# Three-deep ring of token records filled in place, with per-slot scatter semaphores and unrolled group loops on GpSimd, TensorE and VectorE

A Trainium2 kernel in raw Bass, reviewed for correctness before it was run.

## The reference

~~~python
import numpy as np
import jax
import jax.numpy as jnp
def _softmax(x, axis=-1):
    return jax.nn.softmax(x, axis=axis)
def _gelu(x):
    return jax.nn.gelu(x, approximate=True)
def _silu(x):
    return jax.nn.silu(x)
def _sigmoid(x):
    return jax.nn.sigmoid(x)
def _layernorm(x, axis=-1, eps=1e-05):
    m = jnp.mean(x, axis=axis, keepdims=True)
    v = jnp.var(x, axis=axis, keepdims=True)
    return (x - m) / jnp.sqrt(v + eps)
def _scatter_add(tgt, idx, src, axis=0):
    return tgt.at[idx].add(src)
def _segment_sum(src, seg, n):
    return jax.ops.segment_sum(src, seg, n)
kernel_name = 'mk_adaln_d1_jaxref_r8_0cb672'
def setup_inputs(seed: int=0):
    np.random.seed(seed)
    _w = jnp.asarray
    def _L0_attn_setup():
        import jax, jax.numpy as jnp
        import numpy as np
        HEADS = 8
        BLOCK = 32
        key = jax.random.key(seed)
        ks = jax.random.split(key, 4)
        b, n, d, f = (4, 512, 128, 128)
        x = jax.random.normal(ks[0], (b, n, d), dtype=jnp.float32)
        w_qkv = jax.random.normal(ks[1], (3 * d, d), dtype=jnp.float32) * d ** (-0.5)
        w_out = jax.random.normal(ks[2], (d, d), dtype=jnp.float32) * d ** (-0.5)
        b_out = jnp.zeros((d,), dtype=jnp.float32)
        proj = jax.random.normal(ks[3], (HEADS, d // HEADS, f), dtype=jnp.float32) * (d // HEADS) ** (-0.5)
        return {'x': x, 'w_qkv': w_qkv, 'w_out': w_out, 'b_out': b_out, 'proj': proj}
    _L0_attn_in = _L0_attn_setup()
    def _L0_ffn_setup():
        import jax, jax.numpy as jnp
        import numpy as np
        E, D, F, GATE_DIM = (8, 128, 512, 16)
        B, T = (2, 256)
        key = jax.random.key(seed)
        ks = jax.random.split(key, 7)
        s = 0.02
        return {'hidden_states': jax.random.normal(ks[0], (B, T, D), dtype=jnp.float32), 'w_red': jax.random.normal(ks[1], (D, GATE_DIM), dtype=jnp.float32) * s, 'wg': jax.random.normal(ks[2], (E, GATE_DIM), dtype=jnp.float32), 'w1': jax.random.normal(ks[3], (E, D, F), dtype=jnp.float32) * s, 'b1': jax.random.normal(ks[4], (E, F), dtype=jnp.float32) * s, 'w2': jax.random.normal(ks[5], (E, F, D), dtype=jnp.float32) * s, 'b2': jax.random.normal(ks[6], (E, D), dtype=jnp.float32) * s}
    _L0_ffn_in = _L0_ffn_setup()
    _L0_c = _w((lambda *s: np.random.randn(*s).astype(np.float32) * 0.05)(4, 128))
    _L0_wmod = _w((lambda *s: np.random.randn(*s).astype(np.float32) * 0.05)(128, 6 * 128) * 128 ** (-0.5))
    _d = {'L0_attn_x': _L0_attn_in['x'], 'L0_attn_w_qkv': _L0_attn_in['w_qkv'], 'L0_attn_w_out': _L0_attn_in['w_out'], 'L0_attn_b_out': _L0_attn_in['b_out'], 'L0_attn_proj': _L0_attn_in['proj'], 'L0_ffn_w_red': _L0_ffn_in['w_red'], 'L0_ffn_wg': _L0_ffn_in['wg'], 'L0_ffn_w1': _L0_ffn_in['w1'], 'L0_ffn_b1': _L0_ffn_in['b1'], 'L0_ffn_w2': _L0_ffn_in['w2'], 'L0_ffn_b2': _L0_ffn_in['b2'], 'L0_c': _L0_c, 'L0_wmod': _L0_wmod}
    _x0 = _d['L0_attn_x']
    _d['L0_attn_x'] = jax.random.normal(jax.random.fold_in(jax.random.key(seed), 1), (4, 1024, 128), dtype=_x0.dtype)
    del _x0
    return _d
def reference(L0_attn_x, L0_attn_w_qkv, L0_attn_w_out, L0_attn_b_out, L0_attn_proj, L0_ffn_w_red, L0_ffn_wg, L0_ffn_w1, L0_ffn_b1, L0_ffn_w2, L0_ffn_b2, L0_c, L0_wmod):
    def _L0_attn_ref(x, w_qkv, w_out, b_out, proj):
        import jax, jax.numpy as jnp
        import numpy as np
        HEADS = 8
        BLOCK = 32
        b, n, d = x.shape
        h = HEADS
        hd = d // h
        nb = n // BLOCK
        qkv = x @ w_qkv.T
        q, k, v = jnp.split(qkv, 3, axis=-1)
        def to_blocks(t):
            return t.reshape(b, n, h, hd).transpose(0, 2, 1, 3).reshape(b, h, nb, BLOCK, hd)
        q, k, v = (to_blocks(q), to_blocks(k), to_blocks(v))
        qp = jax.nn.elu(jnp.einsum('bhcsd,hdf->bhcsf', q, proj)) + 1.0
        kp = jax.nn.elu(jnp.einsum('bhcsd,hdf->bhcsf', k, proj)) + 1.0
        kv = jnp.einsum('bhcsf,bhcsd->bhcfd', kp, v)
        num = jnp.einsum('bhcsf,bhcfd->bhcsd', qp, kv)
        ksum = kp.sum(axis=3)
        z = 1.0 / (jnp.einsum('bhcsf,bhcf->bhcs', qp, ksum) + 1e-08)
        out = num * z[..., None]
        out = out.reshape(b, h, n, hd).transpose(0, 2, 1, 3).reshape(b, n, d)
        return out @ w_out.T + b_out
    def _L0_ffn_ref(hidden_states, w_red, wg, w1, b1, w2, b2):
        import jax, jax.numpy as jnp
        import numpy as np
        E, D, F, GATE_DIM = (8, 128, 512, 16)
        B, T = (2, 256)
        b, t, c = hidden_states.shape
        x = hidden_states.reshape(-1, c)
        red = x @ w_red
        wg_n = wg / jnp.maximum(jnp.linalg.norm(wg, axis=1, keepdims=True), 0.0001)
        logits = red @ wg_n.T
        gates = jax.nn.softmax(logits, axis=1)
        idx = jnp.argmax(gates, axis=1)
        scores = jnp.take_along_axis(gates, idx[:, None], axis=1)
        h = jax.nn.gelu(jnp.einsum('td,edf->etf', x, w1) + b1[:, None, :], approximate=False)
        y = jnp.einsum('etf,efd->etd', h, w2) + b2[:, None, :]
        out = jnp.take_along_axis(y, idx[None, :, None], axis=0)[0]
        out = out * scores
        return out.reshape(b, t, c)
    x = L0_attn_x
    mod = (_silu(L0_c) @ L0_wmod).reshape(L0_c.shape[0], 6, 1, -1)
    sa, ca, ga, sb, cb, gb = (mod[:, 0], mod[:, 1], mod[:, 2], mod[:, 3], mod[:, 4], mod[:, 5])
    ga = (2 * (ga >= 0) - 1) * jnp.maximum(jnp.abs(ga), 0.25)
    gb = (2 * (gb >= 0) - 1) * jnp.maximum(jnp.abs(gb), 0.25)
    h = _layernorm(x, axis=-1) * (1 + ca) + sa
    x = x + ga * _L0_attn_ref(h, L0_attn_w_qkv, L0_attn_w_out, L0_attn_b_out, L0_attn_proj)
    h = _layernorm(x, axis=-1) * (1 + cb) + sb
    x = x + gb * _L0_ffn_ref(h, L0_ffn_w_red, L0_ffn_wg, L0_ffn_w1, L0_ffn_b1, L0_ffn_w2, L0_ffn_b2)
    return x
_drawn_inputs = setup_inputs
def setup_inputs(seed=0):
    import zlib
    import numpy as np
    out = dict(_drawn_inputs(seed))
    spreads = {'L0_attn_b_out': (0.0, 0.341)}
    factors = {'L0_attn_proj': 8.0,
     'L0_ffn_w_red': 8.0,
     'L0_ffn_wg': 8.0,
     'L0_ffn_w1': 8.0,
     'L0_ffn_b1': 8.0,
     'L0_ffn_w2': 8.0,
     'L0_ffn_b2': 23.641}
    for name, (base, spread) in spreads.items():
        noise = np.random.default_rng([zlib.crc32(name.encode()), seed]).standard_normal(out[name].shape)
        drawn = base * np.exp(spread * noise) if base else spread * noise
        out[name] = jnp.asarray(drawn.astype(out[name].dtype))
    for name, factor in factors.items():
        out[name] = (out[name] * factor).astype(out[name].dtype)
    return out
~~~

## The kernel before

This version passed the check below.

Parts that the change does not touch are left out, as marked.

~~~python
from contextlib import ExitStack
import concourse.bass as bass
from concourse import mybir
P = 128
ALU = mybir.AluOpType
ACT = mybir.ActivationFunctionType
AX = mybir.AxisListType
F32 = mybir.dt.float32
F32R = mybir.dt.float32r
BF16 = mybir.dt.bfloat16
I32 = mybir.dt.int32
EPS = 1e-5
def adaln_kernel(nc, x, w_qkv, w_out, b_out, proj, w_red, wg, w1, b1_t, w2, b2, c_cols, wmod, out):
    B, N, D = x.shape
    H, HD, FEAT = proj.shape
    E, _, F = w1.shape
    GD = w_red.shape[1]
    T = B * N
    NT = T // P
    TG = 4
    GT = TG * P
    NG = T // GT
    GB_ = N // GT
    BLK = 32
    NC = P // BLK
    VW = HD + 1
    HH = H // 2
    FC = F // P
    REGION = T + P
    DUMMY = E * REGION
    SLOTS = NT + E - 1
    RING = 6
    WHOLE = SLOTS // RING * RING
    HEAD = RING - 1
    BODY = HEAD + (SLOTS - 1 - HEAD) // RING * RING
    R = 3 * D + 1
    assert D == P and FEAT == P and H * HD == P and HH == NC and 2 * HD == BLK
    xf = x.rearrange("b n d -> (b n) d")
    of = out.rearrange("b n d -> (b n) d")
    sorted_rows = nc.dram_tensor("sorted_rows", [DUMMY + P, R], F32, kind="Internal").ap()
    ctx = ExitStack()
    with ctx:
        def sb(name, shape, dt=F32):
            return ctx.enter_context(nc.sbuf_tensor(name, shape, dt))
        def sem(name):
            return ctx.enter_context(nc.semaphore(name))
# ... lines 47 to 55 left out
        wo_g = sb("wo_g", [P, B, P])
        bout_bc = sb("bout_bc", [P, D])
        wmod_sb = sb("wmod_sb", [P, 6 * D])
        cT = sb("cT", [P, B])
        ecT = sb("ecT", [P, B])
        siluT = sb("siluT", [P, B])
        silu_bc = sb("silu_bc", [P, B, P])
        modT = sb("modT", [P, 2, NG])
        mod_bc = sb("mod_bc", [P, B, 4, D])
        signs = sb("signs", [P, B, 2, D])
        mags = sb("mags", [P, B, 2, D])
        wred_sb = sb("wred_sb", [P, GD])
        wredT = sb("wredT", [GD, P])
        wg_sb = sb("wg_sb", [E, GD])
        wg_sq = sb("wg_sq", [E, GD])
        wg_n = sb("wg_n", [E, 4])
        wg_u = sb("wg_u", [E, GD])
        wgT = sb("wgT", [GD, E])
        w_gate = sb("w_gate", [P, E])
        w1b2 = sb("w1b2", [P, E * (F + D)])
# ... lines 76 to 96 left out
        ebuf = sb("ebuf", [P, 2, 2, GT])
        phi = sb("phi", [P, 4, 2, GT])
        a_sb = sb("a_sb", [P, 2, HH, TG, BLK])
        vbd = sb("vbd", [P, TG, H, NC, VW])
        den = sb("den", [P, TG * NC])
        rden = sb("rden", [P, TG * NC])
        o_sb = sb("o_sb", [P, TG * NC, 2, HD])
        oT = sb("oT", [P, TG, P])
        xb = sb("xb", [P, TG, D])
        x2 = sb("x2", [P, TG, D])
        ln2_st = sb("ln2_st", [P, TG, 6])
        ln2_mv = sb("ln2_mv", [P, TG, 2])
        ln2_rs = sb("ln2_rs", [P, TG])
        h2 = sb("h2", [P, TG, D])
        h2m = sb("h2m", [P, TG, D])
        h2T = sb("h2T", [P, TG, P])
        top = sb("top", [P, TG])
        lgd = sb("lgd", [P, TG, E])
        lge = sb("lge", [P, TG, E])
        lgs = sb("lgs", [P, TG])
        score = sb("score", [P, TG])
        cand = sb("cand", [P, TG, E])
        cmax = sb("cmax", [P, TG])
        pick = sb("pick", [P, TG, E], BF16)
        carry = sb("carry", [P, E])
        posf = sb("posf", [P, TG, E])
        posr3 = sb("posr3", [P, TG, E])
        posr = sb("posr", [P, TG])
        pos = sb("pos", [P, TG], I32)
        lg_sb = sb("lg_sb", [P, TG, E])
        rec = sb("rec", [P, TG, R])
        rec_last = phi[:, :, :, :].rearrange("p a b n -> p (a b n)")[:, 0:TG * R].rearrange("p (t r) -> p t r", t=TG)
        pos_last = sb("pos_last", [P, TG], I32)
        def is_last(g):
            return isinstance(g, int) and g == NG - 1
        def x2_of(g):
            return rec_last[:, :, D:2 * D] if is_last(g) else x2[:, :, :]
        def h2m_of(g):
            return rec_last[:, :, 0:D] if is_last(g) else h2m[:, :, :]
        cnt = sb("cnt", [P, E])
        full = sb("full", [P, E, NT])
        nt = sb("nt", [P, E])
        endt = sb("endt", [P, 2, E])
        skip = sb("skip", [P, E])
        past = sb("past", [P, SLOTS, E])
        hop = sb("hop", [P, SLOTS, E])
        expf = sb("expf", [P, 2, SLOTS])
        rowf = sb("rowf", [P, 2, SLOTS])
# ... lines 145 to 159 left out
        ps = ctx.enter_context(nc.psum_tensor("ps", [P, 8, 512], F32))
# ... lines 161 to 167 left out
        l_exp = sem("l_exp")
        c_pool = sem("c_pool"); c_dve = sem("c_dve"); c_mix = sem("c_mix"); c_exp = sem("c_exp"); set_silu = sem("set_silu")
        p_mix = sem("p_mix"); p_cols = sem("p_cols"); p_wv = sem("p_wv"); p_rows = sem("p_rows"); p_turn = sem("p_turn"); p_gate = sem("p_gate")
        set_khi = sem("set_khi"); set_mix = sem("set_mix"); set_cols = sem("set_cols"); set_wv = sem("set_wv"); set_rows = sem("set_rows")
        set_mod = sem("set_mod"); c_mod = sem("c_mod"); set_turn = sem("set_turn"); set_gate = sem("set_gate"); set_wg = sem("set_wg")
        set_perm = sem("set_perm"); c_wg = sem("c_wg"); c_wgr = sem("c_wgr"); set_wog = sem("set_wog"); set_bout = sem("set_bout")
        s_x = sem("s_x"); s_a = sem("s_a"); s_av = sem("s_av"); s_y = sem("s_y"); s_xt = sem("s_xt")
        s_v = sem("s_v"); s_h2t = sem("s_h2t"); s_lg = sem("s_lg"); s_rk = sem("s_rk")
        s_exp = sem("s_exp"); s_asb = sem("s_asb"); s_ht = sem("s_ht"); s_h2ts = sem("s_h2ts"); s_ex = sem("s_ex")
        s_neg = sem("s_neg"); s_xb = sem("s_xb"); s_rec = sem("s_rec"); s_gbs = sem("s_gbs"); s_scat = sem("s_scat")
        s_phi = sem("s_phi"); s_ln1 = sem("s_ln1"); s_xn = sem("s_xn"); s_vbd = sem("s_vbd"); s_nrm = sem("s_nrm")
        s_on = sem("s_on"); s_ot = sem("s_ot"); s_x2 = sem("s_x2"); s_ln2 = sem("s_ln2"); s_h2 = sem("s_h2")
        s_rt = sem("s_rt"); s_pick = sem("s_pick"); s_sc = sem("s_sc"); s_lgd = sem("s_lgd"); s_ps = sem("s_ps"); s_pos = sem("s_pos")
        s_hi = sem("s_hi"); s_lo = sem("s_lo"); s_vs = sem("s_vs"); s_nh = sem("s_nh"); s_lgs = sem("s_lgs"); s_ids = sem("s_ids"); s_xc = sem("s_xc"); s_nm = sem("s_nm"); s_gs = sem("s_gs"); s_pr = sem("s_pr"); f_s = sem("f_s"); seq_pool = sem("seq_pool"); seq_dve = sem("seq_dve"); seq_sp = sem("seq_sp"); s_rs1 = sem("s_rs1"); s_rs2 = sem("s_rs2"); s_tab = sem("s_tab"); s_cr = sem("s_cr"); s_table = sem("s_table"); s_tail = sem("s_tail")
        f_in = [sem(f"f_in{b}") for b in range(RING)]
        f_t = sem("f_t"); f_table = sem("f_table"); f_ts = sem("f_ts"); f_w = sem("f_w"); f_h = sem("f_h"); f_g = sem("f_g")
        f_y = sem("f_y"); f_yd = sem("f_yd");
        f_out = [sem(f"f_out{b}") for b in range(RING)]
        block = ctx.enter_context(nc.Block())
        def pad_region(eng, e):
            row = eng.value_load(carry_i[0:1, e:e + 1], min_val=e * REGION, max_val=e * REGION + T)
            eng.dma_start(sorted_rows[bass.ds(row, P), :], pad_rec[:, :]).then_inc(s_tail, 16)
        @block.sync
        def _(sp):
# ... lines 192 to 200 left out
            sp.dma_start(wg_sb[:, :], wg).then_inc(l_gate, 16)
            sp.dma_start(x_all[:, TG:NT, :], xt[:, TG:NT, :]).then_inc(l_x, 16)
            by_expert = w1b2[:, :].rearrange("p (e f) -> p e f", e=E)
            sp.dma_start(by_expert[:, :, 0:F], w1.rearrange("e d f -> d e f")).then_inc(l_exp, 16)
            sp.dma_start(w2_sb[:, :].rearrange("p (e c d) -> p e c d", e=E, c=FC),
                         w2.rearrange("e (c p) d -> p e c d", p=P)).then_inc(l_exp, 16)
            sp.dma_start(b1_cols[:, :], b1_t).then_inc(l_exp, 16)
            sp.dma_start(by_expert[:, :, F:F + D], b2.rearrange("(a e) f -> a e f", a=1).partition_broadcast(P)).then_inc(l_exp, 16)
            sp.wait_ge(c_dve, 1)
            sp.dma_start(sorted_rows[DUMMY:DUMMY + P, :], pad_rec[:, :]).then_inc(s_tail, 16)
            def copy_record(g, first):
                sp.wait_ge(s_h2, g + 1)
                sp.sem_inc(seq_sp, 1)
                if not first:
                    sp.wait_ge(s_scat, 16 * TG * g)
                sp.dma_start(rec[:, :, 0:D], h2m[:, :, :]).then_inc(s_rec, 16)
                sp.dma_start(rec[:, :, D:2 * D], x2[:, :, :]).then_inc(s_rec, 16)
            copy_record(0, True)
            with sp.Fori(1, NG - 1) as g:
                copy_record(g, False)
            sp.wait_ge(s_table, 1)
            for e in range(E // 2):
                pad_region(sp, e)
            sp.wait_ge(s_table, 2)
            first_rows = [sp.value_load(row_i[0:1, s:s + 1], min_val=0, max_val=DUMMY) for s in range(RING)]
            sp.wait_ge(s_tail, 16 * (E + 1))
            sp.wait_ge(s_scat, 16 * NT)
            def load_slot(s, b):
                row = sp.value_load(row_i[0:1, bass.ds(s, 1)], min_val=0, max_val=DUMMY)
                sp.dma_start(rin[:, b, :], sorted_rows[bass.ds(row, P), :]).then_inc(f_in[b], 16)
            def reload_slot(s, b):
                sp.wait_ge(f_yd, s - RING + 1)
                load_slot(s, b)
            for s, row in enumerate(first_rows):
                sp.dma_start(rin[:, s, :], sorted_rows[bass.ds(row, P), :]).then_inc(f_in[s], 16)
            with sp.Fori(RING, WHOLE - RING + 1, RING) as s:
                for b in range(RING):
# ... lines 238 to 241 left out
        def _(pool):
            g_ = nc.gpsimd
            g_.memset(ident[:, :], 0.0).then_inc(c_pool, 1)
            g_.memset(ones_b[:, :], 1.0).then_inc(c_pool, 1)
            g_.memset(blk_mask[:, :, :], 1.0).then_inc(c_pool, 1)
            g_.memset(neg_half[:, :], -0.5)
            g_.iota(tiles128[:, :], [[P, NT]], base=0, channel_multiplier=0, allow_small_or_imprecise_dtypes=True)
# ... lines 249 to 270 left out
            def rsqrt(out, in_, done):
                n = in_.shape[0]
                g_.tensor_tensor(out, in_, neg_half[0:n, 0:in_.shape[1]], ALU.pow).then_inc(done, 1)
            def norm1_apply(g):
                pool.wait_ge(l_x, 16)
                pool.wait_ge(s_ln1, 3 * g + 3)
                rsqrt(ln1_rs[:, :], ln1_ve[:, :], s_rs1)
                g_.tensor_tensor(xc[:, :, :], x_all[:, bass.ds(g * TG, TG), :], ln1_mv[:, :, 0:1].broadcast_to([P, TG, D]),
                                 ALU.subtract).then_inc(s_xc, 1)
                pool.wait_ge(s_rs1, g + 1)
                pool.wait_ge(s_xc, g)
                pool.wait_ge(s_xt, g)
                g_.tensor_tensor(xn[:, :, :], xc[:, :, :], ln1_rs[:, :].unsqueeze(2).broadcast_to([P, TG, D]),
# ... lines 284 to 286 left out
            def setup_rows():
# ... lines 288 to 293 left out
                g_.tensor_tensor(mod_bc[:, :, 0, :], mod_bc[:, :, 0, :],
                                 bout_bc[:, :].unsqueeze(1).broadcast_to([P, B, D]), ALU.mult).then_inc(set_bout, 1)
            def wait_then(s, value):
                pool.wait_ge(s, value)
                pool.sem_inc(seq_pool, 1)
            def residual_base(g, first):
# ... lines 300 to 304 left out
                g_.tensor_tensor(xb[:, :, :], x_all[:, bass.ds(g * TG, TG), :],
                                 mod_bc[:, bass.ds(g // GB_, 1), 0, :].broadcast_to([P, TG, D]), ALU.add).then_inc(s_xb, 1)
            def split_lo(g):
                pool.wait_ge(s_hi, g + 1)
                g_.tensor_tensor(hT_lo[:, bass.ds(g % 2, 1), :].rearrange("p a n -> p (a n)"), hT[:, :],
                                 hT_hi[:, bass.ds(g % 2, 1), :].rearrange("p a n -> p (a n)").bitcast(F32), ALU.subtract).then_inc(s_lo, 1)
            def norm2_scale(g, first):
                pool.wait_ge(s_rs2, g + 1)
                pool.wait_ge(s_nh, g + 1)
                g_.tensor_tensor(h2[:, :, :], h2[:, :, :], ln2_rs[:, :].unsqueeze(2).broadcast_to([P, TG, D]), ALU.mult).then_inc(s_nm, 1)
                pool.wait_ge(s_nm, g + 1)
                if not first:
                    pool.wait_ge(s_h2t, g)
                    pool.wait_ge(s_rec, 32 * g)
                g_.tensor_tensor(h2m[:, :, :], h2[:, :, :], mod_bc[:, bass.ds(g // GB_, 1), 1, :].broadcast_to([P, TG, D]),
                                 ALU.add).then_inc(s_h2, 1)
            def build_scale(g, first):
                pool.wait_ge(s_sc, g + 1)
                if not first and not is_last(g):
                    wait_then(s_scat, 16 * TG * g)
                if is_last(g):
                    pool.wait_ge(s_h2, NG)
                to = rec_last if is_last(g) else rec
                g_.tensor_copy(to[:, :, 3 * D:3 * D + 1], ids[:, bass.ds(g * TG, TG)].unsqueeze(2)).then_inc(s_ids, 1)
                g_.tensor_tensor(to[:, :, 2 * D:3 * D], mod_bc[:, bass.ds(g // GB_, 1), 3, :].broadcast_to([P, TG, D]),
                                 score[:, :].unsqueeze(2).broadcast_to([P, TG, D]), ALU.mult).then_inc(s_gbs, 1)
            def scatter(g):
                pool.wait_ge(s_pos, g + 1)
                pool.wait_ge(s_gbs, g + 1)
                pool.wait_ge(s_ids, g + 1)
                if is_last(g):
                    pool.wait_ge(s_h2, NG)
                else:
                    wait_then(s_rec, 32 * (g + 1))
                rows, rows_at = (rec_last, pos_last) if is_last(g) else (rec, pos)
                for t in range(TG):
                    g_.indirect_dma_start(out=sorted_rows[:, :],
                                          out_offset=bass.IndirectOffsetOnAxis(ap=rows_at[:, t:t + 1], axis=0),
                                          in_=rows[:, t, :], in_offset=None).then_inc(s_scat, 16)
            def step(g, nxt=False, prev=False, prev2=False, prev3=False, firstp=False, firstp2=False):
                if prev2:
                    norm2_scale(g - 2, firstp2)
                if prev3:
                    scatter(g - 3)
                if prev:
                    residual_base(g - 1, firstp)
                if nxt:
                    norm1_apply(g + 1)
# ... lines 353 to 359 left out
                if prev2:
                    build_scale(g - 2, firstp2)
                if prev:
                    pool.wait_ge(s_ln2, 3 * g)
                    rsqrt(ln2_rs[:, :], ln2_ve[:, :], s_rs2)
            split_lo(0)
            step(0, nxt=True)
            step(1, nxt=True, prev=True, firstp=True)
            step(2, nxt=True, prev=True, prev2=True, firstp2=True)
            step(3, nxt=True, prev=True, prev2=True, prev3=True)
            with pool.Fori(4, NG - 1) as g:
                step(g, nxt=True, prev=True, prev2=True, prev3=True)
            step(NG - 1, prev=True, prev2=True, prev3=True)
            norm2_scale(NG - 2, False)
            residual_base(NG - 1, False)
            scatter(NG - 3)
            pool.wait_ge(s_ln2, 3 * NG)
            rsqrt(ln2_rs[:, :], ln2_ve[:, :], s_rs2)
            build_scale(NG - 2, False)
            scatter(NG - 2)
# ... lines 380 to 394 left out
        def _(act):
# ... lines 396 to 400 left out
            def exp_head(g, h, between):
                act.wait_ge(s_x, 2 * (H * g + h + 1))
                if not (isinstance(g, int) and g == 0 and h < 2):
                    act.wait_ge(s_phi, 2 * (H * g + h - 1))
                nc.scalar.activation(ebuf[:, h % 2, :, :], x_ps[h % 2], ACT.Relu, scale=-1.0).then_inc(s_neg, 1)
                between()
                act.wait_ge(s_neg, H * g + h + 1)
                for j in range(2):
                    nc.scalar.activation(ebuf[:, h % 2, j, :], ebuf[:, h % 2, j, :], ACT.Exp, scale=-1.0).then_inc(s_exp, 1)
# ... lines 410 to 414 left out
            def keep_hT(g, first):
# ... lines 416 to 418 left out
                else:
                    act.wait_ge(s_v, g)
                    act.wait_ge(s_lo, g)
                nc.scalar.activation(hT[:, :], t_ps, ACT.Identity, bias=modT[:, 0, bass.ds(g, 1)],
                                     scale=modT[:, 1, bass.ds(g, 1)]).then_inc(s_ht, 1)
            def keep_v(g, first):
                act.wait_ge(s_v, g + 1)
                if not first:
                    act.wait_ge(s_vbd, g)
                nc.scalar.copy(vals[:, :, :, :].rearrange("p t h d -> p (t h d)"), t_ps).then_inc(s_vs, 1)
            def keep_h2T(g):
                act.wait_ge(s_h2t, g + 1)
                nc.scalar.copy(h2T[:, :, :].rearrange("p t d -> p (t d)"), t_ps if is_last(g) else m_ps).then_inc(s_h2ts, 1)
            def keep_logits(g):
                act.wait_ge(s_lg, g + 1)
                if not (isinstance(g, int) and g == 0):
                    act.wait_ge(s_lgd, g)
                nc.scalar.copy(lg_sb[:, :, :].rearrange("p t e -> p (t e)"), (ps[:, 6, :] if is_last(g) else m_ps)[:, 0:TG * E]).then_inc(s_lgs, 1)
            def gate_exp(g):
                act.wait_ge(s_lgd, g + 1)
                nc.scalar.activation(lge[:, :, :], lgd[:, :, :], ACT.Exp).then_inc(s_ex, 1)
            def step(g, now, prev, prev2, nxt, first=False, first2=False):
                for h in range(H):
                    def older():
# ... lines 443 to 502 left out
        def _(pe):
# ... lines 504 to 594 left out
            def turn_h2(g, bank=m_ps):
                pe.wait_ge(s_h2, g + 1)
                for t in range(TG):
                    last = nc.tensor.transpose(bank[:, t * P:(t + 1) * P], h2m_of(g)[:, t, :], ident[:, :])
# ... lines 599 to 604 left out
            def rank(g):
# ... lines 606 to 612 left out
                last.then_inc(s_rk, 1)
            def step(g, prev, prev2, nxt):
                for h in range(H):
                    feats(g, h)
# ... lines 617 to 620 left out
                    if h == 5 and prev:
                        if prev2:
                            pe.wait_ge(s_lgs, g - 1)
                        project_out(g - 1)
                    if h == 7 and prev2:
# ... lines 626 to 642 left out
                    if h == 2 and prev2:
                        if not (isinstance(g, int) and g == 2):
                            pe.wait_ge(s_pos, g - 2)
                        pe.wait_ge(s_x2, g - 1)
                        turn_h2(g - 2)
                    if h == 2 and prev:
                        apply_values(g - 1, 1, False)
                    if h == 5 and nxt:
                        turn_xn(g + 1, False)
            step(0, False, False, True)
            step(1, True, False, True)
            with pe.Fori(2, NG - 1) as g:
                step(g, True, True, True)
            step(NG - 1, True, True, False)
            for half in range(2):
                scores(NG - 1, H - 2 + half)
                keep_busy(5, x_ps[0][:, 0, :])
                apply_values(NG - 1, half, False)
            pe.wait_ge(s_pos, NG - 2)
            turn_h2(NG - 2)
            keep_busy(4, x_ps[0][:, 0, :])
            project_out(NG - 1, t_ps)
            gate(NG - 2)
            pe.wait_ge(s_lgs, NG - 1)
            rank(NG - 2)
            keep_busy(8, x_ps[0][:, 0, :])
            pe.wait_ge(s_x2, NG)
            turn_h2(NG - 1, t_ps)
            gate(NG - 1, ps[:, 6, :])
            pe.wait_ge(s_pos, NG - 1)
            rank(NG - 1)
            def turn_in(s, b, k):
# ... lines 675 to 687 left out
            def outer(s, b, e):
                if not (isinstance(s, int) and s < 2):
                    pe.wait_ge(f_s, 2 * (s - 2) + 1)
                pe.wait_ge(f_g, s + 1)
                for c_ in range(FC):
# ... lines 693 to 695 left out
            keep_busy(22, x_ps[0][:, 0, :])
            pe.wait_ge(s_table, 2)
            pe.wait_ge(l_exp, 64)
            pe.wait_ge(s_pos, NG)
            keep_busy(24, x_ps[0][:, 0, :])
            turn_in(0, 0, 0)
# ... lines 702 to 719 left out
        def _(dve):
            v = nc.vector
            v.memset(pad_rec[:, 0:3 * D], 0.0)
            v.memset(pad_rec[:, 3 * D:R], float(T)).then_inc(c_dve, 1)
            def norm1_stats(g, tiles, first):
                if first:
                    dve.wait_ge(l_x0, 16)
# ... lines 727 to 784 left out
            v.tensor_copy(vbd[:, :, :, :, HD:VW].rearrange("p t h c o -> p (t h) (c o)"),
                          blk_mask[:, :, 0].unsqueeze(1).broadcast_to([P, TG * H, NC])).then_inc(c_dve, 1)
            def setup_rows(b):
                dve.wait_ge(p_rows, b + 1)
                v.tensor_copy(mod_bc[:, b, :, :].rearrange("p j d -> p (j d)"), m_ps).then_inc(set_rows, 1)
            def setup_norms():
                dve.wait_ge(l_gate, 64)
# ... lines 792 to 796 left out
                dve.wait_ge(c_wg, 2)
                v.tensor_scalar(wg_n[:, 1:2], wg_n[:, 0:1], 1e-8, None, ALU.max).then_inc(c_wg, 1)
            def setup_wg():
                dve.wait_ge(c_wgr, 1)
                v.tensor_scalar(wg_u[:, :], wg_sb[:, :], wg_n[:, 2:3], None, ALU.mult).then_inc(set_wg, 1)
            rows = mod_bc[:, :, 0:4:3, :]
            def setup_mod_a():
# ... lines 804 to 809 left out
            def setup_mod_b():
                v.tensor_scalar(mod_bc[:, :, 2, :], mod_bc[:, :, 2, :], 1.0, None, ALU.add)
                dve.wait_ge(c_mod, 1)
                v.tensor_scalar(mags[:, :, :, :], mags[:, :, :, :], 0.25, None, ALU.max).then_inc(c_mod, 1)
                dve.wait_ge(c_mod, 2)
                for j in range(2):
# ... lines 816 to 833 left out
            def keep_values(g, c, first):
                dve.wait_ge(s_vs, g + 1)
                if not first:
                    dve.wait_ge(s_av, 2 * g)
# ... lines 838 to 843 left out
            def normalise_sum(g, half):
                dve.wait_ge(s_av, 2 * g + half + 1)
                v.tensor_scalar(den[:, :], o3[:, :, HD], 1e-8, None, ALU.add).then_inc(s_nrm, 1)
            def normalise_inverse(g, half):
                dve.wait_ge(s_nrm, 2 * (2 * g + half) + 1)
# ... lines 849 to 852 left out
                                ALU.mult).then_inc(s_on, 1)
            def turn_o(g, first):
                dve.wait_ge(s_on, 2 * g + 2)
                if not first:
                    dve.wait_ge(s_y, g)
                v.transpose(oT[:, :, :].rearrange("p t s -> p (t s)"), o_sb[:, :, :, :].rearrange("p u s d -> p (u s d)")).then_inc(s_ot, 1)
            def residual(g):
                dve.wait_ge(s_y, g + 1)
                dve.wait_ge(s_xb, g + 1)
                if not (isinstance(g, int) and g == 0) and not is_last(g):
                    dve.wait_ge(s_rec, 32 * g)
                v.tensor_tensor(x2_of(g), (t_ps if is_last(g) else m_ps).rearrange("p (t d) -> p t d", t=TG), xb[:, :, :], ALU.add).then_inc(s_x2, 1)
            def norm2_stats(g):
                dve.wait_ge(s_x2, g + 1)
                for t in range(TG):
                    last = v.bn_stats(ln2_st[:, t, :], x2_of(g)[:, t, :])
                last.then_inc(s_ln2, 1)
            def norm2_moments(g):
                dve.wait_ge(s_ln2, 3 * g + 1)
                dve.sem_inc(seq_dve, 1)
# ... lines 873 to 875 left out
                dve.wait_ge(s_ln2, 3 * g + 2)
                v.tensor_scalar(ln2_ve[:, :], ln2_mv[:, :, 1], EPS, None, ALU.add).then_inc(s_ln2, 1)
            def norm2_center(g, tiles, first):
                if not first:
                    dve.wait_ge(s_h2, g)
                for t in tiles:
                    last = v.scalar_tensor_tensor(out=h2[:, t, :], in0=x2_of(g)[:, t, :], scalar=ln2_mv[:, t, 0:1],
                                                  in1=mod_bc[:, bass.ds(g // GB_, 1), 2, :].rearrange("p a d -> p (a d)"),
                                                  op0=ALU.subtract, op1=ALU.mult)
                if TG - 1 in tiles:
                    last.then_inc(s_nh, 1)
            def norm2_scale_last():
                dve.wait_ge(s_rs2, NG)
                dve.wait_ge(s_nh, NG)
                v.tensor_tensor(h2[:, :, :], h2[:, :, :], ln2_rs[:, :].unsqueeze(2).broadcast_to([P, TG, D]), ALU.mult).then_inc(s_nm, 1)
                dve.wait_ge(s_nm, NG)
                v.tensor_tensor(h2m_of(NG - 1), h2[:, :, :], mod_bc[:, B - 1:B, 1, :].broadcast_to([P, TG, D]),
                                ALU.add).then_inc(s_h2, 1)
            def route_max(g):
                dve.wait_ge(s_lgs, g + 1)
                v.tensor_reduce(top[:, :], lg_sb[:, :, :], AX.X, ALU.max).then_inc(s_rt, 1)
            def route_below(g):
                dve.wait_ge(s_rt, 3 * g + 1)
                v.tensor_tensor(lgd[:, :, :], lg_sb[:, :, :], top[:, :].unsqueeze(2).broadcast_to([P, TG, E]), ALU.subtract).then_inc(s_lgd, 1)
            def route_first(g):
                dve.wait_ge(s_lgd, g + 1)
                v.scalar_tensor_tensor(out=cand[:, :, :], in0=lgd[:, :, :], scalar=0.0,
                                       in1=rev[:, :].unsqueeze(1).broadcast_to([P, TG, E]), op0=ALU.is_ge, op1=ALU.mult).then_inc(s_rt, 1)
                dve.wait_ge(s_rt, 3 * g + 2)
                v.tensor_reduce(cmax[:, :], cand[:, :, :], AX.X, ALU.max).then_inc(s_rt, 1)
# ... lines 906 to 908 left out
            def score_sum(g):
                dve.wait_ge(s_ex, g + 1)
                v.tensor_reduce(lgs[:, :], lge[:, :, :], AX.X, ALU.add).then_inc(s_gs, 1)
            def score_inverse(g, first):
                dve.wait_ge(s_gs, g + 1)
                if not first:
                    dve.wait_ge(s_gbs, g)
                v.reciprocal(score[:, :], lgs[:, :]).then_inc(s_sc, 1)
            def position_rows(g):
                dve.wait_ge(s_rk, g + 1)
                dve.wait_ge(s_cr, g + 1)
                v.tensor_tensor(posf[:, :, :], m_ps[:, 0:TG * E].rearrange("p (t e) -> p t e", e=E),
                                carry[:, :].unsqueeze(1).broadcast_to([P, TG, E]), ALU.add).then_inc(s_ps, 1)
            def position_own(g):
                dve.wait_ge(s_ps, 2 * g + 1)
                v.tensor_tensor(carry[:, :], m_ps[:, TG * E:(TG + 1) * E], carry[:, :], ALU.add).then_inc(s_cr, 1)
                v.tensor_tensor(posr3[:, :, :], posf[:, :, :], pick[:, :, :], ALU.mult).then_inc(s_ps, 1)
            def position_sum(g):
                dve.wait_ge(s_ps, 2 * g + 2)
                v.tensor_reduce(posr[:, :], posr3[:, :, :], AX.X, ALU.add).then_inc(s_pr, 1)
            def position_out(g, first):
                dve.wait_ge(s_pr, g + 1)
                if not first and not is_last(g):
                    dve.wait_ge(s_scat, 16 * TG * g)
                v.tensor_copy((pos_last if is_last(g) else pos)[:, :], posr[:, :]).then_inc(s_pos, 1)
            def step(g, prev, prev2, nxt, first=False, firstp=False, firstp2=False):
                for h in range(H):
                    features(g, h)
                    if isinstance(g, int) and g == 0:
                        if h == 0:
                            setup_norms()
                        if h < B:
                            setup_rows(h)
                        if h == 3:
# ... lines 943 to 1007 left out
                        if prev2:
                            position_sum(g - 2)
                        if prev:
                            norm2_center(g - 1, range(2, TG), firstp)
                        if prev2:
                            position_out(g - 2, firstp2)
            step(0, False, False, True, first=True)
            step(1, True, False, True, firstp=True)
            step(2, True, True, True, firstp2=True)
            with dve.Fori(3, NG - 1) as g:
                step(g, True, True, True)
            step(NG - 1, True, True, False)
            for half in range(2):
                normalise_sum(NG - 1, half)
                normalise_inverse(NG - 1, half)
                normalise_out(NG - 1, half)
            turn_o(NG - 1, False)
            residual(NG - 1)
            norm2_stats(NG - 1)
# ... lines 1027 to 1046 left out
            position_sum(NG - 1)
            v.tensor_copy(carry_i[:, :], carry[:, :]).then_inc(s_table, 1)
            position_out(NG - 1, False)
            v.tensor_tensor(cnt[:, :], carry[:, :], region0[:, :], ALU.subtract).then_inc(s_tab, 1)
            dve.wait_ge(s_tab, 1)
            v.tensor_tensor(full[:, :, :], cnt[:, :].unsqueeze(2).broadcast_to([P, E, NT]),
                            tiles128[:, :].unsqueeze(1).broadcast_to([P, E, NT]), ALU.is_gt).then_inc(s_tab, 1)
            dve.wait_ge(s_tab, 2)
            v.tensor_reduce(nt[:, :], full[:, :, :], AX.X, ALU.add).then_inc(s_tab, 1)
            dve.wait_ge(s_tab, 3)
            v.tensor_scalar(skip[:, :], nt[:, :], -float(P), float(REGION), ALU.mult, ALU.add)
            v.tensor_copy(endt[:, 0, :], nt[:, :]).then_inc(s_tab, 1)
            src, n = 0, 4
            for sh in (1, 2, 4):
                dve.wait_ge(s_tab, n)
                v.tensor_copy(endt[:, 1 - src, 0:sh], endt[:, src, 0:sh])
                v.tensor_tensor(endt[:, 1 - src, sh:E], endt[:, src, sh:E], endt[:, src, 0:E - sh], ALU.add).then_inc(s_tab, 1)
                src, n = 1 - src, n + 1
            dve.wait_ge(s_tab, 7)
            v.tensor_tensor(past[:, :, :], slot_no[:, :].unsqueeze(2).broadcast_to([P, SLOTS, E]),
                            endt[:, src, :].unsqueeze(1).broadcast_to([P, SLOTS, E]), ALU.is_ge).then_inc(s_tab, 1)
            dve.wait_ge(s_tab, 8)
            v.tensor_tensor(hop[:, :, :], past[:, :, :], skip[:, :].unsqueeze(1).broadcast_to([P, SLOTS, E]), ALU.mult)
            v.tensor_reduce(expf[:, 0, :], past[:, :, :], AX.X, ALU.add).then_inc(s_tab, 1)
            dve.wait_ge(s_tab, 9)
            v.tensor_scalar(exp_i[:, :], expf[:, 0, :], float(E - 1), None, ALU.min)
            v.tensor_reduce(rowf[:, 0, :], hop[:, :, :], AX.X, ALU.add).then_inc(s_tab, 1)
            dve.wait_ge(s_tab, 10)
            v.scalar_tensor_tensor(out=rowf[:, 1, :], in0=slot_no[:, :], scalar=float(P), in1=rowf[:, 0, :],
                                   op0=ALU.mult, op1=ALU.add).then_inc(s_tab, 1)
            dve.wait_ge(s_tab, 11)
            v.tensor_scalar(row_i[:, :], rowf[:, 1, :], float(DUMMY), None, ALU.min).then_inc(s_table, 1)
            dve.wait_ge(s_table, 2)
            def expert_of(s):
                return dve.value_load(exp_i[0:1, bass.ds(s, 1)], min_val=0, max_val=E - 1)
            def take_weights(s, b):
                e = dve.value_load(exp_i[0:1, bass.ds(s, 1)], min_val=0, max_val=E - 1)
                v.tensor_copy(w_slot[b], w1b2[:, bass.ds(e * (F + D), F + D)]).then_inc(f_w, 1)
            def finish(s, b, k):
                dve.wait_ge(f_w, s + 1)
                dve.wait_ge(f_y, s + 1)
                v.tensor_tensor(y1[:, b % 2, :], ps[:, 6 + b % 2, 0:D], w_slot[b][:, F:F + D], ALU.add).then_inc(f_s, 1)
                if not (isinstance(s, int) and s < RING):
                    dve.wait_ge(f_out[b], 16 * k)
                v.tensor_copy(tok[:, b:b + 1], rin[:, b, 3 * D:R])
                dve.wait_ge(f_s, 2 * s + 1)
                v.tensor_tensor(y2[:, b % 2, :], y1[:, b % 2, :], rin[:, b, 2 * D:3 * D], ALU.mult).then_inc(f_s, 1)
                dve.wait_ge(f_s, 2 * s + 2)
                v.tensor_tensor(yo[:, b, :], y2[:, b % 2, :], rin[:, b, D:2 * D], ALU.add).then_inc(f_yd, 1)
# ... lines 1096 to 1110 left out
_INS = ["L0_attn_x", "L0_attn_w_qkv", "L0_attn_w_out", "L0_attn_b_out", "L0_attn_proj", "L0_ffn_w_red", "L0_ffn_wg",
        "L0_ffn_w1", "L0_ffn_b1", "L0_ffn_w2", "L0_ffn_b2", "L0_c", "L0_wmod"]
def kernel(**inputs):
# ... lines 1114 to 1118 left out
    for name in _INS:
# ... lines 1120 to 1125 left out
        args.append(nc.dram_tensor(f"in_{name}", a.shape, mybir.dt.from_np(a.dtype), kind="ExternalInput").ap())
    shape = inputs["L0_attn_x"].shape
    out = nc.dram_tensor("out_0", shape, F32, kind="ExternalOutput").ap()
# ... lines 1129 to 1132 left out
~~~

## The change

The change removes the staging copies that moved `h2m` and `x2` into the scatter record by DMA. VectorE and GpSimd now write the normalised row, the residual, the scaled gate and the token id straight into one of three record slots, chosen by `g % RECS`, and the indirect scatter reads from that slot. Each slot has its own completion semaphore, so a slot is refilled only after its previous scatter has landed, while scatters of neighbouring groups may overlap. The group loops on three engines become Python loops so that slot indices are constants, and the setup scratch `signs` and `mags` moves into slots that are not yet in use.

~~~diff
--- before.py
+++ after.py
@@ -28,8 +28,9 @@
     FC = F // P
     REGION = T + P
     DUMMY = E * REGION
     SLOTS = NT + E - 1
+    RECS = 3
     RING = 6
     WHOLE = SLOTS // RING * RING
     HEAD = RING - 1
     BODY = HEAD + (SLOTS - 1 - HEAD) // RING * RING
@@ -61,10 +62,8 @@
         siluT = sb("siluT", [P, B])
         silu_bc = sb("silu_bc", [P, B, P])
         modT = sb("modT", [P, 2, NG])
         mod_bc = sb("mod_bc", [P, B, 4, D])
-        signs = sb("signs", [P, B, 2, D])
-        mags = sb("mags", [P, B, 2, D])
         wred_sb = sb("wred_sb", [P, GD])
         wredT = sb("wredT", [GD, P])
         wg_sb = sb("wg_sb", [E, GD])
         wg_sq = sb("wg_sq", [E, GD])
@@ -102,14 +101,12 @@
         rden = sb("rden", [P, TG * NC])
         o_sb = sb("o_sb", [P, TG * NC, 2, HD])
         oT = sb("oT", [P, TG, P])
         xb = sb("xb", [P, TG, D])
-        x2 = sb("x2", [P, TG, D])
         ln2_st = sb("ln2_st", [P, TG, 6])
         ln2_mv = sb("ln2_mv", [P, TG, 2])
         ln2_rs = sb("ln2_rs", [P, TG])
         h2 = sb("h2", [P, TG, D])
-        h2m = sb("h2m", [P, TG, D])
         h2T = sb("h2T", [P, TG, P])
         top = sb("top", [P, TG])
         lgd = sb("lgd", [P, TG, E])
         lge = sb("lge", [P, TG, E])
@@ -121,19 +118,25 @@
         carry = sb("carry", [P, E])
         posf = sb("posf", [P, TG, E])
         posr3 = sb("posr3", [P, TG, E])
         posr = sb("posr", [P, TG])
-        pos = sb("pos", [P, TG], I32)
+        pos = sb("pos", [P, RECS, TG], I32)
         lg_sb = sb("lg_sb", [P, TG, E])
-        rec = sb("rec", [P, TG, R])
-        rec_last = phi[:, :, :, :].rearrange("p a b n -> p (a b n)")[:, 0:TG * R].rearrange("p (t r) -> p t r", t=TG)
-        pos_last = sb("pos_last", [P, TG], I32)
+        rec = sb("rec", [P, RECS, TG * R])
+        signs = rec[:, 2, 0:2 * B * D].rearrange("p (b j d) -> p b j d", b=B, j=2)
+        mags = rec[:, 1, 0:2 * B * D].rearrange("p (b j d) -> p b j d", b=B, j=2)
+        def rec_of(g):
+            if isinstance(g, int):
+                return rec[:, g % RECS, :].rearrange("p (t r) -> p t r", t=TG)
+            return rec[:, bass.ds(g % RECS, 1), :].rearrange("p a (t r) -> p (a t) r", t=TG)
+        def pos_of(g):
+            return pos[:, bass.ds(g % RECS, 1), :].rearrange("p a t -> p (a t)")
         def is_last(g):
             return isinstance(g, int) and g == NG - 1
         def x2_of(g):
-            return rec_last[:, :, D:2 * D] if is_last(g) else x2[:, :, :]
+            return rec_of(g)[:, :, D:2 * D]
         def h2m_of(g):
-            return rec_last[:, :, 0:D] if is_last(g) else h2m[:, :, :]
+            return rec_of(g)[:, :, 0:D]
         cnt = sb("cnt", [P, E])
         full = sb("full", [P, E, NT])
         nt = sb("nt", [P, E])
         endt = sb("endt", [P, 2, E])
@@ -173,13 +176,13 @@
         set_perm = sem("set_perm"); c_wg = sem("c_wg"); c_wgr = sem("c_wgr"); set_wog = sem("set_wog"); set_bout = sem("set_bout")
         s_x = sem("s_x"); s_a = sem("s_a"); s_av = sem("s_av"); s_y = sem("s_y"); s_xt = sem("s_xt")
         s_v = sem("s_v"); s_h2t = sem("s_h2t"); s_lg = sem("s_lg"); s_rk = sem("s_rk")
         s_exp = sem("s_exp"); s_asb = sem("s_asb"); s_ht = sem("s_ht"); s_h2ts = sem("s_h2ts"); s_ex = sem("s_ex")
-        s_neg = sem("s_neg"); s_xb = sem("s_xb"); s_rec = sem("s_rec"); s_gbs = sem("s_gbs"); s_scat = sem("s_scat")
+        s_neg = sem("s_neg"); s_xb = sem("s_xb"); s_gbs = sem("s_gbs"); s_scat = [sem(f"s_scat{i}") for i in range(RECS)]
         s_phi = sem("s_phi"); s_ln1 = sem("s_ln1"); s_xn = sem("s_xn"); s_vbd = sem("s_vbd"); s_nrm = sem("s_nrm")
         s_on = sem("s_on"); s_ot = sem("s_ot"); s_x2 = sem("s_x2"); s_ln2 = sem("s_ln2"); s_h2 = sem("s_h2")
         s_rt = sem("s_rt"); s_pick = sem("s_pick"); s_sc = sem("s_sc"); s_lgd = sem("s_lgd"); s_ps = sem("s_ps"); s_pos = sem("s_pos")
-        s_hi = sem("s_hi"); s_lo = sem("s_lo"); s_vs = sem("s_vs"); s_nh = sem("s_nh"); s_lgs = sem("s_lgs"); s_ids = sem("s_ids"); s_xc = sem("s_xc"); s_nm = sem("s_nm"); s_gs = sem("s_gs"); s_pr = sem("s_pr"); f_s = sem("f_s"); seq_pool = sem("seq_pool"); seq_dve = sem("seq_dve"); seq_sp = sem("seq_sp"); s_rs1 = sem("s_rs1"); s_rs2 = sem("s_rs2"); s_tab = sem("s_tab"); s_cr = sem("s_cr"); s_table = sem("s_table"); s_tail = sem("s_tail")
+        s_hi = sem("s_hi"); s_lo = sem("s_lo"); s_vs = sem("s_vs"); s_nh = sem("s_nh"); s_lgs = sem("s_lgs"); s_ids = sem("s_ids"); s_xc = sem("s_xc"); s_nm = sem("s_nm"); s_gs = sem("s_gs"); s_pr = sem("s_pr"); f_s = sem("f_s"); seq_pool = sem("seq_pool"); seq_dve = sem("seq_dve"); s_rs1 = sem("s_rs1"); s_rs2 = sem("s_rs2"); s_tab = sem("s_tab"); s_cr = sem("s_cr"); s_table = sem("s_table"); s_tail = sem("s_tail")
         f_in = [sem(f"f_in{b}") for b in range(RING)]
         f_t = sem("f_t"); f_table = sem("f_table"); f_ts = sem("f_ts"); f_w = sem("f_w"); f_h = sem("f_h"); f_g = sem("f_g")
         f_y = sem("f_y"); f_yd = sem("f_yd");
         f_out = [sem(f"f_out{b}") for b in range(RING)]
@@ -207,25 +210,16 @@
             sp.dma_start(b1_cols[:, :], b1_t).then_inc(l_exp, 16)
             sp.dma_start(by_expert[:, :, F:F + D], b2.rearrange("(a e) f -> a e f", a=1).partition_broadcast(P)).then_inc(l_exp, 16)
             sp.wait_ge(c_dve, 1)
             sp.dma_start(sorted_rows[DUMMY:DUMMY + P, :], pad_rec[:, :]).then_inc(s_tail, 16)
-            def copy_record(g, first):
-                sp.wait_ge(s_h2, g + 1)
-                sp.sem_inc(seq_sp, 1)
-                if not first:
-                    sp.wait_ge(s_scat, 16 * TG * g)
-                sp.dma_start(rec[:, :, 0:D], h2m[:, :, :]).then_inc(s_rec, 16)
-                sp.dma_start(rec[:, :, D:2 * D], x2[:, :, :]).then_inc(s_rec, 16)
-            copy_record(0, True)
-            with sp.Fori(1, NG - 1) as g:
-                copy_record(g, False)
             sp.wait_ge(s_table, 1)
             for e in range(E // 2):
                 pad_region(sp, e)
             sp.wait_ge(s_table, 2)
             first_rows = [sp.value_load(row_i[0:1, s:s + 1], min_val=0, max_val=DUMMY) for s in range(RING)]
             sp.wait_ge(s_tail, 16 * (E + 1))
-            sp.wait_ge(s_scat, 16 * NT)
+            for i in range(RECS):
+                sp.wait_ge(s_scat[i], 16 * TG * ((NG - i + RECS - 1) // RECS))
             def load_slot(s, b):
                 row = sp.value_load(row_i[0:1, bass.ds(s, 1)], min_val=0, max_val=DUMMY)
                 sp.dma_start(rin[:, b, :], sorted_rows[bass.ds(row, P), :]).then_inc(f_in[b], 16)
             def reload_slot(s, b):
@@ -314,34 +308,26 @@
                 g_.tensor_tensor(h2[:, :, :], h2[:, :, :], ln2_rs[:, :].unsqueeze(2).broadcast_to([P, TG, D]), ALU.mult).then_inc(s_nm, 1)
                 pool.wait_ge(s_nm, g + 1)
                 if not first:
                     pool.wait_ge(s_h2t, g)
-                    pool.wait_ge(s_rec, 32 * g)
-                g_.tensor_tensor(h2m[:, :, :], h2[:, :, :], mod_bc[:, bass.ds(g // GB_, 1), 1, :].broadcast_to([P, TG, D]),
+                g_.tensor_tensor(h2m_of(g), h2[:, :, :], mod_bc[:, bass.ds(g // GB_, 1), 1, :].broadcast_to([P, TG, D]),
                                  ALU.add).then_inc(s_h2, 1)
             def build_scale(g, first):
                 pool.wait_ge(s_sc, g + 1)
-                if not first and not is_last(g):
-                    wait_then(s_scat, 16 * TG * g)
-                if is_last(g):
-                    pool.wait_ge(s_h2, NG)
-                to = rec_last if is_last(g) else rec
+                to = rec_of(g)
                 g_.tensor_copy(to[:, :, 3 * D:3 * D + 1], ids[:, bass.ds(g * TG, TG)].unsqueeze(2)).then_inc(s_ids, 1)
                 g_.tensor_tensor(to[:, :, 2 * D:3 * D], mod_bc[:, bass.ds(g // GB_, 1), 3, :].broadcast_to([P, TG, D]),
                                  score[:, :].unsqueeze(2).broadcast_to([P, TG, D]), ALU.mult).then_inc(s_gbs, 1)
-            def scatter(g):
-                pool.wait_ge(s_pos, g + 1)
-                pool.wait_ge(s_gbs, g + 1)
-                pool.wait_ge(s_ids, g + 1)
-                if is_last(g):
-                    pool.wait_ge(s_h2, NG)
-                else:
-                    wait_then(s_rec, 32 * (g + 1))
-                rows, rows_at = (rec_last, pos_last) if is_last(g) else (rec, pos)
-                for t in range(TG):
+            def scatter(g, tiles=range(TG)):
+                if 0 in tiles:
+                    pool.wait_ge(s_pos, g + 1)
+                    pool.wait_ge(s_gbs, g + 1)
+                    pool.wait_ge(s_ids, g + 1)
+                    pool.wait_ge(s_h2, g + 1)
+                for t in tiles:
                     g_.indirect_dma_start(out=sorted_rows[:, :],
-                                          out_offset=bass.IndirectOffsetOnAxis(ap=rows_at[:, t:t + 1], axis=0),
-                                          in_=rows[:, t, :], in_offset=None).then_inc(s_scat, 16)
+                                          out_offset=bass.IndirectOffsetOnAxis(ap=pos[:, g % RECS, t:t + 1], axis=0),
+                                          in_=rec[:, g % RECS, t * R:(t + 1) * R], in_offset=None).then_inc(s_scat[g % RECS], 16)
             def step(g, nxt=False, prev=False, prev2=False, prev3=False, firstp=False, firstp2=False):
                 if prev2:
                     norm2_scale(g - 2, firstp2)
                 if prev3:
@@ -365,10 +351,9 @@
             split_lo(0)
             step(0, nxt=True)
             step(1, nxt=True, prev=True, firstp=True)
             step(2, nxt=True, prev=True, prev2=True, firstp2=True)
-            step(3, nxt=True, prev=True, prev2=True, prev3=True)
-            with pool.Fori(4, NG - 1) as g:
+            for g in range(3, NG - 1):
                 step(g, nxt=True, prev=True, prev2=True, prev3=True)
             step(NG - 1, prev=True, prev2=True, prev3=True)
             norm2_scale(NG - 2, False)
             residual_base(NG - 1, False)
@@ -650,9 +635,9 @@
                     if h == 5 and nxt:
                         turn_xn(g + 1, False)
             step(0, False, False, True)
             step(1, True, False, True)
-            with pe.Fori(2, NG - 1) as g:
+            for g in range(2, NG - 1):
                 step(g, True, True, True)
             step(NG - 1, True, True, False)
             for half in range(2):
                 scores(NG - 1, H - 2 + half)
@@ -858,10 +843,10 @@
                 v.transpose(oT[:, :, :].rearrange("p t s -> p (t s)"), o_sb[:, :, :, :].rearrange("p u s d -> p (u s d)")).then_inc(s_ot, 1)
             def residual(g):
                 dve.wait_ge(s_y, g + 1)
                 dve.wait_ge(s_xb, g + 1)
-                if not (isinstance(g, int) and g == 0) and not is_last(g):
-                    dve.wait_ge(s_rec, 32 * g)
+                if g >= RECS:
+                    dve.wait_ge(s_scat[g % RECS], 16 * TG * (g // RECS))
                 v.tensor_tensor(x2_of(g), (t_ps if is_last(g) else m_ps).rearrange("p (t d) -> p t d", t=TG), xb[:, :, :], ALU.add).then_inc(s_x2, 1)
             def norm2_stats(g):
                 dve.wait_ge(s_x2, g + 1)
                 for t in range(TG):
@@ -927,11 +912,9 @@
                 dve.wait_ge(s_ps, 2 * g + 2)
                 v.tensor_reduce(posr[:, :], posr3[:, :, :], AX.X, ALU.add).then_inc(s_pr, 1)
             def position_out(g, first):
                 dve.wait_ge(s_pr, g + 1)
-                if not first and not is_last(g):
-                    dve.wait_ge(s_scat, 16 * TG * g)
-                v.tensor_copy((pos_last if is_last(g) else pos)[:, :], posr[:, :]).then_inc(s_pos, 1)
+                v.tensor_copy(pos_of(g), posr[:, :]).then_inc(s_pos, 1)
             def step(g, prev, prev2, nxt, first=False, firstp=False, firstp2=False):
                 for h in range(H):
                     features(g, h)
                     if isinstance(g, int) and g == 0:
@@ -1013,9 +996,9 @@
                             position_out(g - 2, firstp2)
             step(0, False, False, True, first=True)
             step(1, True, False, True, firstp=True)
             step(2, True, True, True, firstp2=True)
-            with dve.Fori(3, NG - 1) as g:
+            for g in range(3, NG - 1):
                 step(g, True, True, True)
             step(NG - 1, True, True, False)
             for half in range(2):
                 normalise_sum(NG - 1, half)
~~~

## The check

The check is the build for the chip, then a run in the instruction-level simulator with its race detector on. The run must end, and the outputs must be finite and agree with the reference within bounds. The ways it can end:

A. it passes
B. a data race: two accesses to the same memory (SBUF, PSUM or DRAM) that nothing orders, a PSUM bank conflict among them
C. a semaphore race: a wait that different increments can meet, or an increment or clear that is not ordered with a wait and can change what the wait sees
D. deadlock or hang: instructions wait on each other for ever, whether the build finds the cycle, the simulator stops, or the run times out
E. NaN or inf turns up in an output or on the way
F. wrong values: finite, but they differ from the reference by more than the check allows
G. a read of memory that was never written or still holds another tile's data, or an access out of bounds
H. the build refuses the kernel: no space, an operand or instruction that the hardware rules do not allow, or a check of the builder such as low-precision accumulation
I. the chip stops the program with an error

## The review, before the run

Sizes: NG = 8, TG = 4, R = 385, RECS = 3. Slot 0 serves groups 0, 3, 6; slot 1 serves 1, 4, 7; slot 2 serves 2, 5.

**Record reuse against scatters in flight (least trusted).**
- The only guard is in `residual`: `dve.wait_ge(s_scat[g % RECS], 16 * TG * (g // RECS))`. Group 3 waits for 64 on slot 0, group 6 for 128, group 4 for 64 on slot 1, group 7 for 128, and group 5 for 64 on slot 2. A group's scatter adds 4 × 16 = 64, so each wait means `scatter(g-3)` has landed.
- The next scatter of a slot follows this wait through `s_pos`, so no later increment can satisfy it early.
- The other writers inherit the order. `norm2_scale` waits on `s_nh`, and `build_scale` on `s_sc`; VectorE raises both after `residual(g)`. `position_out` follows on VectorE itself, so dropping its own wait is sound.

**Scatter inputs.** h2m is covered by `pool.wait_ge(s_h2, g + 1)`, gate and id by `s_gbs` and `s_ids`. x2 and `pos` are covered by `s_pos`, which VectorE raises after `residual`. Columns 128 + 128 + 128 + 1 = 385, so every scattered byte is written.

**PE reads of h2m.** GpSimd keeps `pool.wait_ge(s_h2t, g)`. `norm2_scale_last` writes slot 1, last transposed for group 4. It waits for `s_rs2` at 8, and GpSimd raises that after waiting for `s_h2t` at 6.

**Orders formerly carried by `s_rec`.** `ln2_ve` is the doubtful one: VectorE rewrites it for group g after GpSimd's rsqrt has read group g-1. `residual(g)` still waits for `s_xb` at g+1. GpSimd issues that `residual_base` after `norm2_scale(g-1)`, which waited for `s_rs2` at g, so the read is finished. `h2` keeps its `s_h2` wait. The shared `m_ps` bank keeps explicit `s_pos`, `s_x2` and `s_lgs` waits.

**Final SP waits.** `(NG - i + RECS - 1) // RECS` gives 3, 3, 2, so 192, 192 and 128, which match the group counts. The padding DMAs could already overlap the last scatters before the change, and they target different rows.

**Semaphore ambiguity.** VectorE and GpSimd can now run further ahead of an `s_pos` or `s_h2` wait. Increments up to the seventh of `s_h2` come from GpSimd in order. VectorE's eighth follows its own `s_h2` wait at 7 in `norm2_center`.

**Deadlock.** VectorE step g needs `scatter(g-4)`, issued in GpSimd step g-1. That needs `position_out(g-4)` from VectorE step g-2, plus `build_scale` and `norm2_scale` from GpSimd step g-2. In the tail, `residual(7)` needs `scatter(4)`, issued in GpSimd step 7, and `residual_base(7)` precedes `scatter(5)`. No cycle.

**Aliased scratch.** `signs` and `mags` take 1024 of 1540 floats. The setup that uses them appears to belong to VectorE's group 0. Slot 1 is first overwritten by `residual(1)` in step 2 and slot 2 in step 3. GpSimd's writes follow through `s_nh`.

**Unrolling.** Integer g changes the `isinstance` branches only where meant. PE step 2 now skips a wait for `s_pos` at 0, which was empty. The visible calls with g + 1 = 7 do not consult `is_last`. ACT keeps its loop and touches no record.

**Shapes and alignment.** Row stride is 1540 bytes and slot stride 6160, both multiples of 4 as fp32 needs. The old `rec_last` view already ran with this row stride on PE, VectorE and GpSimd.

**Space.** Per partition, 18480 bytes replace 4096 + 4096 + 2048 + 2048 + 6160 = 18448, and `pos` grows by 16 net. That is about 48 bytes more, a risk only if SBUF was exactly full. Semaphore count is unchanged: three removed, three added.

**Numerics.** The arithmetic is unchanged.

Chances: A 87%, B 4%, C 2%, D 2%, E 0.5%, F 1%, G 0.5%, H 2.5%, I 0.5%.

Forecast: A.

## The result

The version passed the check. It also gave the right result on a Trainium2 chip.

## Why

The build, the simulator run with its race detector and a chip run all came out right. No run with a part left out is shown, so the slips named here are read from the code and marked "not run". With T = 4096 and 512 rows per group, NG is 8, TG is 4 and RECS is 3.

**Refilling a record.** The first write to a slot for a group is `residual(g)`, which now holds `dve.wait_ge(s_scat[g % RECS], 16 * TG * (g // RECS))`. Each group's scatter is four DMAs of 16, so 64 per group. Group 3 waits for 64 on slot 0, group 6 for 128, and group 7 for 128 on slot 1. In each case this is every increment issued so far on that slot, so it means `scatter(g-3)` has landed.
- Without this wait, VectorE could write new x2 rows while the earlier scatter still read the slot. No other visible producer waits on `s_scat` (not run).
- One shared counter would also fall short. In GpSimd's step g+1, `scatter(g-2)` is issued before `residual_base(g)`, which `residual(g)` needs through `s_xb`. Its increments could help meet a wait meant for `scatter(g-3)` (not run). The Trainium skill's "DMA: Bandwidth & Descriptors" describes this hazard and advises one semaphore per in-flight slot.

**The other columns.** GpSimd writes h2m after `pool.wait_ge(s_nh, g + 1)` (for the last group VectorE writes it in `norm2_scale_last`, after waiting for the same count), and the gate and id after `pool.wait_ge(s_sc, g + 1)`. VectorE raises both later than `residual(g)`, so the single slot wait covers them. `position_out(g)` comes later on VectorE than `residual(g)`, so the offsets in `pos` need no wait of their own.

**A complete record at the scatter.** The waits on `s_pos`, `s_gbs`, `s_ids` and `s_h2` cover offsets, gate, id and h2m. For x2, VectorE itself waits on `s_x2` in `norm2_stats` before the later work of that group. The widths 128 + 128 + 128 + 1 fill all 385 columns.

**Orders that `s_rec` used to give.** The `ln2_ve` statistic must not be rewritten before GpSimd has read it for the previous group. `residual(g)` still waits for `s_xb` at g+1. GpSimd raises that after `norm2_scale(g-1)`, which waited for `s_rs2` at g.

**The last transposed record.** `norm2_scale_last` writes slot 1, which PE read for group 4. `s_rs2` reaches 8 only after GpSimd passed `s_h2t` at 6.

**The final read.** SP waits for 192, 192 and 128, since `(NG - i + RECS - 1) // RECS` gives 3, 3 and 2. These total 512, the old 16 × 32. A plain `NG // RECS` would give 128 for each slot and let SP load rows before groups 6 and 7 had landed (not run).

**Loops and indices.** `s_scat[g % RECS]` indexes a Python list, so it needs an integer g. VectorE and GpSimd got Python loops where they wait on or raise these semaphores.

**Scratch.** `signs` and `mags` need 1024 of 1540 floats and sit in slots 2 and 1, which `residual(2)` and `residual(1)` fill first. Slot 0 is filled earliest and was left free.

**Not settled.** Much of the mod setup, the tail of each engine and the last scatter call lie in lines left out. The passing run covers them, but the text cannot be traced. The spare SBUF is not shown; the build shows only that about 48 more bytes per partition fit. No times are shown, so any gain is open.

## On a chip

A simulator pass leaves open whether real DMA completion, with four scatters in flight per semaphore, reports landed data as the waits assume. The skill page "DMA: Bandwidth & Descriptors" says only the full count means that the data has landed, and every printed wait on `s_scat` is for a full multiple of 64. The chip run gave the right result, though it does not show every possible timing.

## The review in hindsight

The forecast was right. The deciding step was the slot count under "Record reuse against scatters in flight", with its conclusion that "each wait means `scatter(g-3)` has landed". It then showed that the other writers inherit that order through `s_nh` and `s_sc`. The search for orders that `s_rec` had carried silently was equally useful, since it found the `ln2_ve` chain that no changed line mentions.

The placing of the scratch setup was rightly hedged with "appears", as those calls are in lines left out.

## What to carry to other kernels

When staging copies and their semaphore are removed, list every order that the semaphore gave, including those between buffers it never named, and find a surviving chain for each. When a ring is filled by several engines, one wait at the first writer covers the DMA's reads of a slot only if every other writer is ordered after it; check any other reader of the slot separately. Give each slot its own DMA semaphore, wait for the full count, and check the final waits slot by slot when the trip count does not divide by the ring depth.
